# A change to a kernel

A Trainium2 kernel in raw Bass. Each change is traced through the code before it is run; then its result is given, and at the end why.

## The inputs

From the reference program:

~~~python
kernel_name = 'mk_conv_attn_hybrid_d2_conv_nchw256_r4_ddac19'
~~~

The reference program's inputs, by name, type and shape:

~~~text
x: float32 [4, 64, 56, 56]
L0_conv_w1c: float32 [32, 64]
L0_conv_b1c: float32 [32]
L0_conv_w2c: float32 [32, 64]
L0_conv_b2c: float32 [32]
L0_conv_w3c: float32 [64, 64]
L0_conv_b3c: float32 [64]
L0_conv_bn1_g: float32 [32]
L0_conv_bn1_b: float32 [32]
L0_conv_bn1_m: float32 [32]
L0_conv_bn1_v: float32 [32]
L0_conv_cw1: float32 [32, 32]
L0_conv_bn2_g: float32 [32]
L0_conv_bn2_b: float32 [32]
L0_conv_bn2_m: float32 [32]
L0_conv_bn2_v: float32 [32]
L0_conv_cw2: float32 [8, 32]
L0_conv_cw2_b: float32 [8]
L1_attn_att_w: float32 [192]
L1_attn_z_w: float32 [64, 128]
L1_attn_z_b: float32 [64]
L1_attn_r_w: float32 [64, 128]
L1_attn_r_b: float32 [64]
L1_attn_f_w: float32 [64, 128]
L1_attn_f_b: float32 [64]
L1_ffn_Wg: float32 [64, 8]
L1_ffn_bg: float32 [8]
L1_ffn_W1: float32 [8, 64, 256]
L1_ffn_b1: float32 [8, 256]
L1_ffn_W2: float32 [8, 256, 64]
L1_ffn_b2: float32 [8, 64]
~~~

## The kernel

This version passes the check below. Parts that the changes do not touch are left out, as marked.

~~~python
from contextlib import ExitStack
import numpy as np
import concourse.bass as bass
from concourse import mybir
F32 = mybir.dt.float32
F16 = mybir.dt.float16
ALU = mybir.AluOpType
ACT = mybir.ActivationFunctionType
AX = mybir.AxisListType
B, C, H, W = 4, 64, 56, 56
PIX = H * W
PAIRS = B // 2
K, PAD = 7, 3
# ... lines 14 to 16 left out
NQ = 4
ROWS = 8
CH = ROWS * W
NCH = H // ROWS
STEPS = 2 * K
# ... lines 22 to 25 left out
BANK = 512
EPS = 1e-5
def taps(j):
    return j // 2, NQ * (j % 2), NQ if j % 2 == 0 else K - NQ
# ... lines 30 to 42 left out
def conv_prepare(nc, x, consts, tok_c, cst, tok, x1, x2p, x3st):
    with ExitStack() as ctx:
        def sb(name, shape, dt=F32):
            return ctx.enter_context(nc.sbuf_tensor(name, shape, dt))
# ... lines 47 to 57 left out
        half = sb("cp_half", [128, 2])
# ... lines 59 to 83 left out
        with nc.Block() as block:
# ... lines 85 to 93 left out
            def _(pool):
                pool.wait_ge(var_ready, 1)
                pool.tensor_tensor(bnv[:, :], bnv[:, :], half[:, :], ALU.pow).then_inc(rstd_ready, 1)
                pool.wait_ge(var_ready, 2)
                pool.tensor_tensor(rstd[:, :], var[:, :], half[:, :], ALU.pow).then_inc(rstd_ready, 1)
            @block.vector
            def _(v):
# ... lines 101 to 106 left out
                v.tensor_copy(half[:, 0:1], vec("mhalf"))
                v.tensor_copy(half[:, 1:2], vec("mhalf"))
# ... lines 109 to 139 left out
                    v.tensor_scalar(xn[:, t, :], xin[:, t, :], gm[:, t, 0:1], rstd[:, t:t + 1],
                                    ALU.subtract, ALU.mult).then_inc(xn_ready, 1)
                x2v = x2p[:, :].rearrange("p (r c) -> p r c", c=WP)
                x3v = x3st[:, :, 0:PADDED].rearrange("p s (r c) -> p s r c", c=WP)
                LATE = PAD + (NCH - 1) * ROWS
                def sides(first, last):
                    for d in range(PAD):
                        for a, b in ((d, 2 * PAD - d), (WP - 1 - d, WP - 1 - 2 * PAD + d)):
                            v.tensor_copy(x2v[:, first:last, a], x2v[:, first:last, b])
                            ins = v.tensor_copy(x3v[:, :, first:last, a], x3v[:, :, first:last, b])
                    return ins
                v.memset(x3st[:, :, PADDED:STAGE], 0.0)
                v.wait_ge(evac_done, 4 * (NCH - 1))
                link(sides(PAD, LATE))
                for d in range(PAD):
                    v.tensor_copy(x2v[:, d, :], x2v[:, 2 * PAD - d, :])
                    v.tensor_copy(x3v[:, :, d, :], x3v[:, :, 2 * PAD - d, :])
                v.wait_ge(evac_done, 4 * NCH)
                link(sides(LATE, PAD + H))
                for d in range(PAD):
                    v.tensor_copy(x2v[:, HP - 1 - d, :], x2v[:, HP - 1 - 2 * PAD + d, :])
                    v.tensor_copy(x3v[:, :, HP - 1 - d, :], x3v[:, :, HP - 1 - 2 * PAD + d, :])
            @block.scalar
            def _(act):
                act.dma_start(cst[:, :], consts).then_inc(c_in, 16)
                act.wait_ge(c_in, 16)
                act.activation(first[:, :], vec("b1"), ACT.Identity, bias=vec("b2"))
                act.wait_ge(bn_ready, 1)
                x2v = x2p[:, :].rearrange("p (r c) -> p r c", c=WP)
                for k in range(NCH):
                    act.wait_ge(conv_done, k + 1)
                    ps = psx[:, k % 2, :, 0:CH]
                    rows = slice(PAD + k * ROWS, PAD + (k + 1) * ROWS)
                    act.activation(x1[:, k * CH:(k + 1) * CH], ps[:, 0, :], ACT.Identity,
                                   bias=tmp[:, 2:3], scale=tmp[:, 0:1]).then_inc(evac_done, 1)
                    act.activation(x2v[:, rows, PAD:PAD + W], ps[:, 1, :].rearrange("p (r c) -> p r c", c=W),
                                   ACT.Identity, bias=tmp[:, 3:4], scale=tmp[:, 0:1]).then_inc(evac_done, 1)
                    for s in range(2):
                        x3v = x3st[:, s, 0:PADDED].rearrange("p (r c) -> p r c", c=WP)
                        act.activation(x3v[:, rows, PAD:PAD + W],
                                       ps[:, 2 + s, :].rearrange("p (r c) -> p r c", c=W), ACT.Identity,
                                       bias=vec("b3b" if s else "b3a")).then_inc(evac_done, 1)
            @block.tensor
            def _(pe):
                def keep_running(times):
                    for _ in range(times):
                        pe.matmul(psx[:, 1, 3, 0:CH], mat("ident"), cst[:, 0:CH], start=True, stop=True)
                pe.wait_ge(c_in, 16)
                pe.wait_ge(bn_ready, 1)
                pe.transpose(psx[:, 1, 0, 0:128], cwt[:, :], mat("ident")).then_inc(cw_turned, 1)
                keep_running(6)
                pe.wait_ge(moments, 1)
                pe.matmul(psx[:, 0, 0, 0:4], mat("pair_mean"), mom[:, :, :].rearrange("p t m -> p (t m)"),
                          start=True, stop=True).then_inc(grouped, 1)
                keep_running(3)
                for k in range(NCH):
                    if k == 1:
                        pe.wait_ge(cw_copied, 1)
                    if k >= 2:
                        pe.wait_ge(evac_done, 4 * (k - 1))
                    for o, name, i in ((0, "w1", 0), (1, "w2", 0), (2, "w3", 0), (3, "w3", PAIRS)):
                        for t in range(PAIRS):
                            if k == 0 and o == 0:
                                pe.wait_ge(xn_ready, t + 1)
                            part = slice(64 * t, 64 * t + 64)
                            ins = pe.matmul(psx[part, k % 2, o, 0:CH], mat(name, i + t)[:, part],
                                            xn[:, t, k * CH:(k + 1) * CH], start=True, stop=True,
                                            tile_position=(0, 64 * t))
                    ins.then_inc(conv_done, 1)
def conv_main(nc, x, cst, front, win, x3st, x3_dram, x3_sent, conv_out, tres_in, early_added, cout, rden_q):
    with ExitStack() as ctx:
        def sb(name, shape, dt=F32):
            return ctx.enter_context(nc.sbuf_tensor(name, shape, dt))
        def psum(name, shape):
            return ctx.enter_context(nc.psum_tensor(name, shape, F32))
        def sem(name):
            return ctx.enter_context(nc.semaphore(name))
        QCH = CH // NQ
        EXT = QCH // 2
        ND, RING = 3, 18
# ... lines 220 to 226 stand in the diff
        rden = sb("cm_rden", [128, CH])
        ps_hid = psum("cm_ps_hid", [128, B, BANK])
        ps_lg = psum("cm_ps_lg", [128, BANK])
        ps_acc = psum("cm_ps_acc", [128, 2, BANK])
        ps_ev = psum("cm_ps_ev", [128, BANK])
        sub_done = sem("cm_sub_done")
        relu_done = sem("cm_relu_done")
        hid_done = sem("cm_hid_done")
        hrelu_done = sem("cm_hrelu_done")
        logit_done = sem("cm_logit_done")
        logit_out = sem("cm_logit_out")
        run_done = sem("cm_run_done")
        rot_done = sem("cm_rot_done")
        top_done = sem("cm_top_done")
        shift_done = sem("cm_shift_done")
        ev_done = sem("cm_ev_done")
        ext_done = sem("cm_ext_done")
        win_in = [sem(f"cm_win_in{a}") for a in range(2)]
        prod_done = sem("cm_prod_done")
        acc_done = sem("cm_acc_done")
        acc_out = sem("cm_acc_out")
        rden_done = sem("cm_rden_done")
        rden_placed = sem("cm_rden_placed")
        wide_done = sem("cm_wide_done")
        wide_out = sem("cm_wide_out")
        out_done = sem("cm_out_done")
        out_sent = sem("cm_out_sent")
        lanes_done = sem("cm_lanes_done")
        flat_ev_done = sem("cm_flat_ev_done")
        pool_prod_done = sem("cm_pool_prod_done")
        N = NCH * STEPS
        SHIFT_D, SUM_D = 17, 18
        LAST = STEPS - 1
        FIRST_TURN, SECOND_TURN = LAST + 2, LAST + 3
        OUT_D, WIDE_D, MUL_D = LAST + SUM_D + 1, LAST + SUM_D + 2, LAST + SUM_D + 3
        TURNS = range(-1, N - STEPS + MUL_D + 1)
        def mat(name, n=128):
            a = CONV_COLS[name][0]
            return cst[:, a:a + n]
        def vec(name):
            a = CONV_COLS["vec"][0] + VEC[name]
            return cst[:, a:a + 1]
# ... lines 269 to 297 stand in the diff
            return win[:, c % 2, 4 * hs:4 * hs + 4, dy * WP:(dy + ROWS) * WP] \
                .rearrange("p s (r c) -> p s r c", c=WP)[:, :, :, x0:x0 + W]
        def lane_bias(s):
            return vec("cw2b" if taps(s % STEPS)[2] == NQ else "cw2b3")
        tres, xa = tokens_of_front(front), second_window(win)
        with nc.Block() as block:
            @block.sync
            def _(sp):
                def fetch(t, cut, arrived):
                    sp.dma_start(tres[:, t, cut], conv_out[2 * t:2 * t + 2].rearrange("b c n -> (b c) n")[:, cut]) \
                        .then_inc(arrived, 16)
                for b in range(B):
                    dst = bass.AP(tensor=x3_dram.tensor, offset=b * NH * SP * STAGE,
                                  ap=[[STAGE, 4], [SP * STAGE, NH], [4 * STAGE, 2], [1, STAGE]])
                    sp.dma_start(dst, x3st[32 * b:32 * b + 32, :, :]).then_inc(x3_sent, 16)
                sp.wait_ge(x3_sent, 64)
                for i in range(NCH + 2):
                    if i < NCH:
                        if i >= 2:
                            sp.wait_ge(prod_done, (i - 1) * 2 * STEPS)
                        for b in range(B):
                            src = bass.AP(tensor=x3_dram.tensor, offset=b * NH * SP * STAGE + i * (ROWS * WP),
                                          ap=[[1, NQ], [SP * STAGE, NH], [STAGE, SP], [1, WIN]])
                            sp.dma_start(win[32 * b:32 * b + 32, i % 2, :, :], src).then_inc(win_in[i % 2], 16)
                    if 2 <= i < NCH + 1:
                        c = i - 2
                        sp.wait_ge(out_done, c + 1)
                        for r in range(4):
                            dst = bass.AP(tensor=conv_out.tensor, offset=r * PIX + c * CH,
                                          ap=[[C * PIX, B], [SP * PIX, NH], [4 * PIX, 2], [1, CH]])
                            sp.dma_start(dst, cout[32 * r:32 * r + 32, :, :]).then_inc(out_sent, 16)
                        sp.wait_ge(out_sent, (c + 1) * 64)
# ... lines 330 to 336 stand in the diff
                                .then_inc(tres_in[t], 16)
            @block.gpsimd
            def _(pool):
                def sub(s):
                    c, k = divmod(s, STEPS)
                    dy, x0, n = taps(k)
                    if s >= ND:
                        pool.wait_ge(hid_done, s - ND + 1)
                    a = bass.AP(tensor=front, offset=c * CH, ap=[[PIX + PADDED, 128], [0, n], [1, CH]])
                    b = bass.AP(tensor=front, offset=c * (ROWS * WP) + PIX + dy * WP + x0,
                                ap=[[PIX + PADDED, 128], [1, n], [WP, ROWS], [1, W]])
                    pool.tensor_tensor(diff[:, s % ND, 0:n, :].rearrange("p n (r c) -> p n r c", c=W),
                                       a.rearrange("p n (r c) -> p n r c", c=W), b, ALU.subtract).then_inc(sub_done, 1)
                def shift(s):
                    c, k = divmod(s, STEPS)
                    if k == 0:
                        pool.wait_ge(top_done, 2 * c + 2)
                    pool.tensor_tensor(lg[:, s % RING, :], lg[:, s % RING, :], topb[:, :],
                                       ALU.subtract).then_inc(shift_done, 1)
                def product(s, hs):
                    c = s // STEPS
                    pool.wait_ge(win_in[c % 2], 64 * (c // 2 + 1))
                    pool.wait_ge(flat_ev_done, pool_halves(s, hs))
                    halves_free(pool, s, hs)
                    ev = lg[:, s % RING, :].unsqueeze(1).broadcast_to([128, 4, CH])
                    pool.tensor_tensor(halves_of(s)[:, hs, :, 0:CH].rearrange("p s (r c) -> p s r c", c=W),
                                       ev.rearrange("p s (r c) -> p s r c", c=W), window_of(s, hs),
                                       ALU.mult).then_inc(pool_prod_done, 1)
# ... lines 365 to 374 stand in the diff
                pool.tensor_tensor(tres[:, 0, early], tres[:, 0, early], xa[:, 0, early],
                                   ALU.add).then_inc(early_added, 1)
            @block.vector
            def _(v):
                def running(s):
                    c, k = divmod(s, STEPS)
                    v.wait_ge(logit_out, s + 1)
                    if k == 0:
                        if c >= 2:
                            v.wait_ge(rot_done, 2 * (c - 1))
                        v.tensor_scalar(top[:, c % 2, :], ps_lg[:, 0:CH], lane_bias(s), None,
                                        ALU.add).then_inc(run_done, 1)
                    else:
                        v.wait_ge(run_done, s)
                        v.scalar_tensor_tensor(out=top[:, c % 2, :], in0=ps_lg[:, 0:CH], scalar=lane_bias(s),
                                               in1=top[:, c % 2, :], op0=ALU.add, op1=ALU.max).then_inc(run_done, 1)
                def across(c, turn):
                    v.wait_ge(rot_done, 2 * c + turn + 1)
                    if turn == 1 and c >= 1:
                        v.wait_ge(shift_done, c * STEPS)
                    v.tensor_tensor(topb[:, :] if turn else top[:, c % 2, :], ps_lg[:, 0:CH], top[:, c % 2, :],
                                    ALU.max).then_inc(top_done, 1)
                def product(s, hs):
                    c, k = divmod(s, STEPS)
                    if by_pool(s, hs):
                        return
                    if k == 0 and hs == 0:
                        v.wait_ge(win_in[c % 2], 64 * (c // 2 + 1))
                    v.wait_ge(ev_done, s + 1)
                    halves_free(v, s, hs)
                    ev = wide_ev(s).unsqueeze(1).broadcast_to([128, 4, CH])
                    v.tensor_tensor(halves_of(s)[:, hs, :, 0:CH].rearrange("p s (r c) -> p s r c", c=W),
                                    ev.rearrange("p s (r c) -> p s r c", c=W), window_of(s, hs),
                                    ALU.mult).then_inc(prod_done, 1)
                v.memset(hid[96:128, 1, :, :], 0.0).then_inc(lanes_done, 1)
                v.memset(rden_d[:, :, :], 0.0).then_inc(lanes_done, 1)
                for T in TURNS:
                    c = chunk_at(T, MUL_D)
                    if c is not None:
                        v.wait_ge(wide_out, c + 1)
                        v.tensor_tensor(cout[:, :, :], cout[:, :, :],
                                        rden[:, :].unsqueeze(1).broadcast_to([128, 2, CH]),
                                        ALU.mult).then_inc(out_done, 1)
                    c = chunk_at(T, WIDE_D)
                    if c is not None:
                        v.wait_ge(acc_out, c + 1)
                        v.reciprocal(rden_q[:, :, :], rden_q[:, :, :]).then_inc(rden_done, 1)
                    if step_at(T, 2) is not None:
                        running(T - 2)
                    if step_at(T, SUM_D) is not None:
# ... lines 425 to 434 stand in the diff
                    n = taps(s % STEPS)[2]
                    act.wait_ge(sub_done, s + 1)
                    act.activation(diff[:, s % ND, 0:n, :], diff[:, s % ND, 0:n, :], ACT.Relu).then_inc(relu_done, 1)
                def hidden(s):
                    n = 32 * taps(s % STEPS)[2]
                    act.wait_ge(hid_done, s + 1)
                    if s >= 2:
                        act.wait_ge(logit_done, s - 1)
                    act.activation(hid[0:n, s % 2, :, :], ps_hid[0:n, :, 0:CH], ACT.Relu,
                                   bias=vec("t2")[0:n]).then_inc(hrelu_done, 1)
                def logits(s):
                    act.wait_ge(logit_done, s + 1)
                    act.activation(lg[:, s % RING, :], ps_lg[:, 0:CH], ACT.Identity,
# ... lines 448 to 456 stand in the diff
                    halves_free(act, s, 1)
                    act.activation(halves_of(s)[:, :, :, CH:CH + EXT],
                                   lg[:, s % RING, :].rearrange("p (r h n) -> p h r n", h=2, n=EXT),
                                   ACT.Exp).then_inc(ext_done, 1)
                    if by_pool(s, 0) or by_pool(s, 1):
                        act.wait_ge(ext_done, s + 1)
                        act.activation(lg[:, s % RING, :], lg[:, s % RING, :], ACT.Exp).then_inc(flat_ev_done, 1)
                def sums_out(c):
                    act.wait_ge(acc_done, (c + 1) * 2 * STEPS)
                    if c >= 1:
                        act.wait_ge(out_sent, c * 64)
                    act.copy(rden_q[:, :, :], ps_acc[:, :, CH:CH + EXT])
                    act.copy(cout[:, :, :], ps_acc[:, :, 0:CH]).then_inc(acc_out, 1)
                def place(c):
                    act.wait_ge(rden_done, c + 1)
                    if c == 0:
                        act.wait_ge(lanes_done, 2)
                    else:
                        act.wait_ge(wide_done, c)
                    for q in range(NQ):
                        part = slice(32 * q, 32 * q + 32)
                        ins = act.copy(rden_d[part, q, :], rden_q[part, :, :].rearrange("p h n -> p (h n)"))
                    ins.then_inc(rden_placed, 1)
                def widened(c):
                    act.wait_ge(wide_done, c + 1)
                    if c >= 1:
                        act.wait_ge(out_done, c)
                    act.copy(rden[:, :], ps_lg[:, 0:CH]).then_inc(wide_out, 1)
                for T in TURNS:
                    if step_at(T, SUM_D) is not None:
                        exp_wide(T - SUM_D)
                    if step_at(T, -1) is not None:
                        front_relu(T + 1)
                    c = chunk_at(T, WIDE_D)
                    if c is not None:
                        place(c)
                    if step_at(T, SUM_D) is not None:
                        exp_ext(T - SUM_D)
                    if step_at(T, 0) is not None:
                        hidden(T)
                    if c is not None:
                        widened(c)
                    c = chunk_at(T, OUT_D)
                    if c is not None:
                        sums_out(c)
                    if step_at(T, 1) is not None:
                        logits(T - 1)
            @block.tensor
            def _(pe):
                def hidden(s):
                    n = taps(s % STEPS)[2]
                    if s >= 1:
                        pe.wait_ge(hrelu_done, s)
                    pe.wait_ge(relu_done, s + 1)
                    for q in range(n):
                        for b in range(B):
                            rows = slice(32 * b, 32 * b + 32)
                            ins = pe.matmul(ps_hid[32 * q:32 * q + 32, b, 0:CH], mat("cw1")[rows, 32 * b:32 * b + 32],
                                            diff[rows, s % ND, q, :], start=True, stop=True,
                                            tile_position=(32 * b, 32 * q))
                    ins.then_inc(hid_done, 1)
                def logits(s):
                    c, k = divmod(s, STEPS)
                    pe.wait_ge(hrelu_done, s + 1)
                    if s >= 1:
                        pe.wait_ge(run_done, s)
                    if k < 2 and c >= 1:
                        pe.wait_ge(top_done, 2 * (c - 1) + k + 1)
                    if s == 1:
                        pe.wait_ge(lanes_done, 1)
                    for b in range(B):
                        ins = pe.matmul(ps_lg[32 * b:32 * b + 32, 0:CH], mat("cw2", 32), hid[:, s % 2, b, :],
                                        start=True, stop=True, tile_position=(0, 32 * b))
                    ins.then_inc(logit_done, 1)
                def rotate(c, turn):
                    pe.wait_ge(run_done, min(N, (c + 1) * STEPS + turn))
                    if turn == 1:
                        pe.wait_ge(top_done, 2 * c + 1)
                    pe.matmul(ps_lg[:, 0:CH], mat("rot1" if turn else "rot2"), top[:, c % 2, :], start=True,
                              stop=True).then_inc(rot_done, 1)
                def widen(c, T):
                    pe.wait_ge(run_done, min(N, T - 1))
                    pe.wait_ge(rden_placed, c + 1)
                    pe.matmul(ps_lg[:, 0:CH], mat("tap_sum_all"), rden_d[:, :, :].rearrange("p q n -> p (q n)"),
                              start=True, stop=True).then_inc(wide_done, 1)
                    pe.wait_ge(wide_out, c + 1)
                def sums(s, hs):
                    c, k = divmod(s, STEPS)
                    if hs == 0:
                        if k == 0 and c >= 1:
                            pe.wait_ge(acc_out, c)
                        pe.wait_ge(ext_done, s + 1)
                    if by_pool(s, hs):
                        pe.wait_ge(pool_prod_done, pool_halves(s, hs))
                    else:
                        pe.wait_ge(prod_done, vector_halves(s, hs))
                    for r in range(4):
                        ins = pe.matmul(ps_acc[32 * r:32 * r + 32, hs, 0:CH + EXT], mat("tap_in", 32),
                                        halves_of(s)[:, hs, r, :], start=(k == 0), stop=(k == STEPS - 1),
                                        tile_position=(0, 32 * r))
                    ins.then_inc(acc_done, 1)
                for T in TURNS:
                    if step_at(T, 0) is not None:
                        hidden(T)
                    if step_at(T, SUM_D + 1) is not None:
# ... lines 562 to 568 stand in the diff
                        widen(c, T)
                    if step_at(T, 1) is not None:
# ... lines 571 to 576 stand in the diff
GROUP = 4
NG = -(-NT // GROUP)
E, HID = 8, 256
HT = E * HID // 128
EP = E // 2
BACK = 13
TOK_COLS, TOK_N = columns([
    ("ident", 128), ("centre", 128), ("drop", 128), ("wx", 3 * 128), ("wa", 3 * C), ("den", 128), ("fold", C), ("tap_sum_all", 128), ("tvec", 12)])
FFN_COLS, FFN_N = columns([
    ("w1", E * HID), ("w2", HT * C), ("b1", HT), ("b2", EP), ("wg", 2 * E), ("bg", 2 * E), ("rank", 2 * E),
    ("spread", 2 * EP * 128)])
TVEC = {n: i for i, n in enumerate(["keep", "one", "wa", "wb", "wc", "bz", "br", "bf"])}
def tokens_of_front(front):
    return front[:, 0:PAIRS * PIX].rearrange("p (t n) -> p t n", t=PAIRS)
def second_window(win):
    return win[:, 1, :, :].rearrange("p s n -> p (s n)")[:, 0:PAIRS * PIX].rearrange("p (t n) -> p t n", t=PAIRS)
def columns_of(k):
    return slice(k * CH, (k + 1) * CH) if isinstance(k, int) else bass.ds(k * CH, CH)
def tile_tokens(n):
    return TT if n < NT - 1 else LAST
def group_tiles(g):
    return range(GROUP * g, min(NT, GROUP * (g + 1)))
def attention(nc, tok, tres, xa, xhat, xT, xs, vh, vl, wa, attn, early_added, tres_in, t1_dram, in_t, rden_dram,
              conv_out, cout, rden_q):
    with ExitStack() as ctx:
        def sb(name, shape, dt=F32):
            return ctx.enter_context(nc.sbuf_tensor(name, shape, dt))
        def psum(name, shape):
            return ctx.enter_context(nc.psum_tensor(name, shape, F32))
        def sem(name):
            return ctx.enter_context(nc.semaphore(name))
        QT = 4
        HALF_KEYS = (NT - 1) // 2 * TT
        KEYS = HALF_KEYS // 4
        LOW = HALF_KEYS + LAST
        END = slice(HALF_KEYS, LOW)
        STRETCH = 96
        PARTS = 8
        MAXIMA = NT * PARTS
        SPREAD, SPREAD_LOW = 16 * 6, 16 * 3
        BLOCK_AT, INVERT_AT = 1, 13
        RB, TURN_BANK, PROJECT_BANK = 3, 1, 2
        BACK_AFTER = 3
        DP, DN = 16, CH // 16
        NP = 3
        prob = sb("at_prob", [128, NP, 2, CH])
        prob_last = sb("at_prob_last", [128, CH])
        mpart = sb("at_mpart", [TT, NT, PARTS])
        mtop = sb("at_mtop", [TT, QT])
        mrow = sb("at_mrow", [QT, TT], F16)
        proj = sb("at_proj", [128, 2 * C])
        proj_first = sb("at_proj_first", [128, 2 * C])
        ones_row = sb("at_ones_row", [2, STRETCH], F16)
        vbias = sb("at_vbias", [128, 1])
        rden = sb("at_rden", [128, CH])
        halves = sb("at_halves", [DP, 2, DN])
        den = sb("at_den", [DP, DN])
        var = sb("at_var", [128, PAIRS, 2 * NT])
        rstd = sb("at_rstd", [128, PAIRS, 2 * NT])
        mhalf = sb("at_mhalf", [128, 2 * NT])
        flat = attn[:, :, :].rearrange("p b n -> p (b n)")
        sq = flat[:, 0:NT * 128].rearrange("p (n c) -> p n c", c=128)
        hi = [attn[:, B - PAIRS + t, :].bitcast(F16)[:, 0:PIX] for t in range(PAIRS)]
        lo = [attn[:, B - PAIRS + t, :].bitcast(F16)[:, PIX:2 * PIX] for t in range(PAIRS)]
        stage = flat[:, 0:2 * CH].rearrange("p (a n) -> p a n", a=2)
        moved_half = flat[:, 2 * CH:4 * CH].rearrange("p (a n) -> p a n", a=2)
        ps_s = psum("at_ps_s", [128, 2, 2, BANK])
        ps_m = psum("at_ps_m", [128, RB, BANK])
        ps_a = psum("at_ps_a", [128, BANK])
        SL = (NT + 1) // 2
        LAG = 2
        folded = sem("at_folded")
        proj_set = sem("at_proj_set")
        ones_set = sem("at_ones_set")
        added = sem("at_added")
        lanes_zero = sem("at_lanes_zero")
        lanes_inverted = sem("at_lanes_inverted")
        lanes_placed = sem("at_lanes_placed")
        widened = sem("at_widened")
        last_out = sem("at_last_out")
# ... lines 657 to 706 left out
        def steps(eng, body):
            assert NCH % 2 == 1
            for b in range(B):
                body(b, 0, b * NCH, b % 2)
                body(b, 1, b * NCH + 1, (b + 1) % 2)
                with eng.Fori(0, (NCH - 3) // 2) as pair:
# ... lines 713 to 754 left out
        def group_columns(g):
            tiles = group_tiles(g)
            return slice(tiles[0] * TT, tiles[0] * TT + sum(tile_tokens(n) for n in tiles))
        def first_bank(k):
            return ps_s[:, k % 4 // 2, k % 2, 0:CH]
        with nc.Block() as block:
            @block.sync
            def _(sp):
# ... lines 763 to 777 left out
                def stack(t):
# ... lines 779 to 789 left out
                    for i in range(2):
                        b = 2 * t + i
                        for half in range(2):
                            keys = slice(half * HALF_KEYS, (half + 1) * HALF_KEYS)
                            sp.dma_start(xs[64 * half:64 * half + C - 1, b, 0:HALF_KEYS],
# ... lines 795 to 798 left out
                        for half in range(2):
                            keys = slice(half * HALF_KEYS, (half + 1) * HALF_KEYS)
                            sp.dma_start(xs[64 * half:64 * half + 64, b, LOW:PIX],
# ... lines 802 to 869 left out
            def _(pe):
# ... lines 871 to 873 left out
                def turn(t, g):
# ... lines 875 to 885 left out
                def turn_back(t, g):
# ... lines 887 to 889 left out
                    elif g >= 2:
# ... lines 891 to 904 left out
                def rough_scores(b, q, i, j):
                    e = rough_range(b, q)[j]
                    a, part = divmod(e, PARTS)
                    kb, half = divmod(part, 2)
                    if j >= RB:
                        pe.wait_ge(rough_max, b * MAXIMA + e - RB + 1)
                    elif j == TURN_BANK and i > 0:
                        pe.wait_ge(top_half, i)
                    elif j == PROJECT_BANK and i > 0 and before(b, q, 1)[0] < B - 1:
                        pe.wait_ge(vl_done, i + NCH)
                    w = query_rows(a)
                    rows = slice(64 * half, 64 * half + 64)
                    queries = vh[rows, b, a * TT:a * TT + w]
                    n = rough_columns(e)
                    pe.matmul(ps_m[0:w, j % RB, 0:n], queries, xs[rows, b, kb * KEYS:kb * KEYS + n], start=True, stop=True,
                              tile_position=(64 * half, 0)).then_inc(rough_done, 1)
                def scores(m, k, n, par, s, part):
# ... lines 922 to 924 left out
                    if s == SL - 1:
                        half = vl if part else vh
                        ins = pe.matmul(bank[0:LAST, 0, :], xs[:, m, END], half[:, m, columns_of(k)],
                                        start=(part == 0), stop=(part == 1))
                    else:
                        for h, half in enumerate((vh, vl)):
                            for a in range(2):
                                rows = slice(64 * a, 64 * a + 64)
                                at = part * LOW + s * TT
                                ins = pe.matmul(bank[:, a, :], xs[rows, m, at:at + TT], half[rows, m, columns_of(k)],
# ... lines 935 to 937 left out
                def sums(m, n, s, a):
                    if a == 0:
                        if s == 0 and isinstance(n, int) and n == 0:
                            pe.wait_ge(prob_zero, 1)
                        elif s == 0:
# ... lines 943 to 957 left out
                for g in range(NG + 2):
                    if g < NG - 2:
                        turn(0, g)
# ... lines 961 to 967 left out
                    if NG - 2 <= g < NG:
                        turn(0, g)
# ... lines 970 to 978 left out
                def body(b, q, i, par):
# ... lines 980 to 990 left out
                    for s in range(SL):
# ... lines 992 to 997 left out
                        elif attend and s == 1 and i > 1:
# ... lines 999 to 1010 left out
                        if not attend:
                            if s == 0:
                                pe.wait_ge(vl_done, NCH)
                            if s < NG:
                                turn(1, s)
# ... lines 1016 to 1030 left out
            def _(act):
# ... lines 1032 to 1039 left out
                def body(b, q, i, par):
# ... lines 1041 to 1043 left out
                    for s in range(SL):
                        if s == BLOCK_AT and step not in ((0, 0), (0, 1)):
                            block_out(i - 2, par)
                        if step != (0, 0):
# ... lines 1048 to 1051 left out
                            elif NP <= s < SL - 1:
                                act.wait_ge(sum_done, n * SL + s - NP + 1)
                            elif s < NP and step != (0, 1):
# ... lines 1055 to 1091 left out
                width = CH // NQ
                for lane in range(NQ):
# ... lines 1094 to 1228 left out
def gates_and_experts(nc, tok, ffn_c, wa, xhat, xT, attn, tres, in_t, t1_dram, rden_dram, total, out):
    with ExitStack() as ctx:
        def sb(name, shape, dt=F32):
            return ctx.enter_context(nc.sbuf_tensor(name, shape, dt))
# ... lines 1233 to 1358 left out
        def tokens_of(g):
            tiles = group_tiles(g)
            return tiles[0] * TT, sum(tile_tokens(n) for n in tiles)
        def order(ep):
            return [((2 * ep + a) * 2 + h, a, h) for h in range(2) for a in range(2)]
        def units(eng, body):
            for u in range(2 * NCH):
                body(*divmod(u, NCH), u, divmod(u - 1, NCH) if u else None)
            for b in range(2, B):
                body(b, 0, b * NCH, (b - 1, NCH - 1))
                with eng.Fori(0, NCH // 2) as pair:
# ... lines 1370 to 1372 left out
        with nc.Block() as block:
# ... lines 1374 to 1405 left out
            def _(pe):
                def gate_input(n):
# ... lines 1408 to 1410 left out
                    elif n == 3 * PLAIN:
                        pe.wait_ge(w_out, NG)
                    elif n >= 4 and n < 3 * PLAIN:
# ... lines 1414 to 1432 left out
                def turn(t, g):
# ... lines 1434 to 1439 left out
                    elif g >= 2:
# ... lines 1441 to 1446 left out
                def turn_back(t, g):
# ... lines 1448 to 1450 left out
                    elif g >= 1:
                        pe.wait_ge(back_out, t * NG + g)
                    elif t > 0:
# ... lines 1454 to 1476 left out
                for i in range(FRONT):
# ... lines 1478 to 1483 left out
                    if 0 <= i - TURN_D < NG:
                        turn(0, i - TURN_D)
# ... lines 1486 to 1491 left out
                def aside(u, p):
# ... lines 1493 to 1498 left out
                    if u in (SECOND_AT, SECOND_AT + 1) and p % 2 == 0 and 4 * (u - SECOND_AT) + p // 2 < NG:
                        turn(1, 4 * (u - SECOND_AT) + p // 2)
# ... lines 1501 to 1507 left out
                def outer(j, b, k, u, before):
# ... lines 1509 to 1513 left out
                    elif j % HP2 == 0 and mixed(b, k) and ep == 1:
                        pe.wait_ge(part_done, u * EP)
                        pe.wait_ge(w_out, 2 * NG)
                    elif j % HP2 == 0:
# ... lines 1518 to 1533 left out
                def body(b, k, u, before):
# ... lines 1535 to 1547 left out
                    for ep in range(EP):
# ... lines 1549 to 1555 left out
                        elif before:
                            weights(*before, u - 1, EP - 1)
                        for j in group:
                            if ep > 0:
                                outer(j - HP2, b, k, u, before)
                            elif before:
# ... lines 1562 to 1580 left out
            def _(act):
                def tanh(t, k, j):
# ... lines 1583 to 1586 left out
                    elif j == 0 and t == 1 and k == EARLY:
# ... lines 1588 to 1874 left out
def token_constants(w):
# ... lines 1876 to 1911 left out
    for i in range(2):
        for e in range(E):
            for half in (0, 32):
                m[half + i * E + e, i, e // 2, e % 2, :] = 1.0
# ... lines 1916 to 1927 left out
def build(nc, x, conv_c, tok_c, ffn_c, out):
# ... lines 1929 to 1932 left out
    with ExitStack() as whole:
        def sb(name, shape):
            return whole.enter_context(nc.sbuf_tensor(name, shape, F32))
# ... lines 1936 to 1942 left out
        rden_q = sb("rden_q", [128, 2, CH // NQ // 2])
# ... lines 1944 to 1955 left out
        with nc.sbuf_tensor("attn", [128, B, PIX], F32) as attn:
            with nc.sbuf_tensor("vh", [128, B, PIX], F16) as vh, nc.sbuf_tensor("vl", [128, B, PIX], F16) as vl:
# ... lines 1958 to 1961 left out
def conv_constants(w):
# ... lines 1963 to 1991 left out
    lanes = [(b, q, h) for b in range(B) for q in range(NQ) for h in range(NH)]
    put("tap_in", np.array([[float(p == (b, p[1], h)) for b in range(B) for h in range(NH)] for p in lanes], f))
    for turn in (1, 2):
        put(f"rot{turn}", np.array([[float(p == (b, (q + turn) % NQ, h)) for b, q, h in lanes] for p in lanes], f))
# ... lines 1996 to 2003 left out
    rows["cw2b3"] = np.where(np.array([q for b, q, h in lanes]) < NQ - 1, rows["cw2b"], f(-1.0e30))
# ... lines 2005 to 2022 left out
~~~

## The check

Each version is built for the chip and then run in the instruction-level simulator with its race detector on. The run must end, and the outputs must be finite and agree with the reference within bounds. A version can fail by a data race, a semaphore race, a deadlock, NaN or inf, wrong values, a read of memory that it has not written, or a refusal by the build. The simulator fills memory that was never written with NaN and refuses most reads of bytes that still belong to an earlier tile. The race detector takes semaphore waits and drains, with what follows from them, as order. Queue order serves between TensorE's matmuls and transposes, except in the row-tile case below; on another engine it does not order a compute instruction's write after an earlier compute instruction's read, whatever the distance. It also counts as data races, when nothing orders them, two engines on one PSUM bank and 32-partition quadrant, reads included; two matmuls from different row tiles of one tiling mode into one bank and quadrant; and two Pool instructions in which different Q7 cores both read or both write the same 16 partitions, the cores being counted from each operand's start partition. A wait on an engine's compute instruction covers its earlier compute instructions. Most reads of SBUF or PSUM bytes last written under another tensor's name are refused, padding included.

## Change 1, to the kernel above

~~~diff
--- before.py
+++ after.py
@@ -220,7 +220,7 @@
         diff = sb("cm_diff", [128, ND, NQ, CH])
         hid = sb("cm_hid", [128, 2, B, CH])
         lg = sb("cm_lg", [128, RING, CH])
-        prod = sb("cm_prod", [128, 2, NQ, CH + EXT])
+        prod = sb("cm_prod", [128, 2, 2, NQ, CH + EXT])
         top = sb("cm_top", [128, 2, CH])
         topb = sb("cm_topb", [128, CH])
         rden_d = sb("cm_rden_d", [128, NQ, QCH])
@@ -269,29 +269,38 @@
         def step_at(T, d):
             return T - d if 0 <= T - d < N else None
         def chunk_at(T, d):
+            if d == SECOND_TURN and T == N + 1:
+                return NCH - 1
             c, k = divmod(T - d, STEPS)
+            if d == SECOND_TURN and c == NCH - 1:
+                return None
             return c if k == 0 and 0 <= c < (NCH - 1 if d in (WIDE_D, MUL_D) else NCH) else None
-        D0 = N - STEPS
+        D0, W0 = N - STEPS, N - SUM_D
         SHIFTS_AHEAD = 6
         spare = diff[:, :, :, :].rearrange("p d q n -> p (d q n)")[:, 0:2 * NQ * (CH + EXT)] \
             .rearrange("p (h q n) -> p h q n", h=2, q=NQ)
+        EARLY_HALVES = [(W0, 1), (W0 + 1, 1)]
         def by_pool(s, hs):
-            return s >= D0 and (2 * (s - D0) + hs) % 3 == 1
+            half = 2 * (s - D0) + hs
+            return (s, hs) in EARLY_HALVES or half >= 4 and half % 3 == 1
         def pool_halves(s, hs):
-            return sum(by_pool(t, h) for t in range(D0, N) for h in range(2) if (t, h) <= (s, hs))
+            return sum(by_pool(t, h) for t in range(W0, N) for h in range(2) if (t, h) <= (s, hs))
         def vector_halves(s, hs):
             return 2 * s + hs + 1 - pool_halves(s, hs)
         def halves_of(s):
-            return spare if s >= D0 and (s - D0) % 2 == 0 else prod
+            if s < D0:
+                return prod[:, s % 2]
+            turn = (s - D0) % 3
+            return prod[:, (D0 + turn - 1) % 2] if turn else spare
         def wide_ev(s):
-            return ps_hid[:, s % B, 0:CH] if s >= D0 else ps_ev[:, 0:CH]
+            return ps_hid[:, s % B, 0:CH] if s >= W0 else ps_ev[:, 0:CH]
         def halves_free(eng, s, hs):
             if s == D0:
                 eng.wait_ge(hid_done, N)
             elif s > D0:
+                eng.wait_ge(acc_done, 2 * (s - 3) + hs + 1)
+            elif s >= 2:
                 eng.wait_ge(acc_done, 2 * (s - 2) + hs + 1)
-            elif s >= 1:
-                eng.wait_ge(acc_done, 2 * (s - 1) + hs + 1)
         def window_of(s, hs):
             c, k = divmod(s, STEPS)
             dy, x0, _ = taps(k)
@@ -330,7 +339,8 @@
                     if i == NCH:
                         sp.wait_ge(sub_done, N)
                         sp.wait_ge(hid_done, N)
-                        sp.wait_ge(prod_done, (NCH - 1) * 2 * STEPS)
+                        sp.wait_ge(prod_done, vector_halves(D0 - 1, 1))
+                        sp.wait_ge(pool_prod_done, len(EARLY_HALVES))
                         for t in range(PAIRS):
                             fetch(t, slice(0, PIX - CH), tres_in[t])
                             sp.dma_start(xa[:, t, :], x[2 * t:2 * t + 2].rearrange("b c h w -> (b c) (h w)")) \
@@ -365,10 +375,13 @@
                 for T in range(-1, N + SHIFT_D + SHIFTS_AHEAD):
                     if step_at(T, -1) is not None:
                         sub(T + 1)
+                    if T - SHIFT_D == D0:
+                        for half in EARLY_HALVES:
+                            product(*half)
                     if step_at(T, SHIFT_D) is not None:
                         shift(T - SHIFT_D)
                     for hs in range(2):
-                        if by_pool(T - SHIFT_D - SHIFTS_AHEAD, hs):
+                        if T - SHIFT_D - SHIFTS_AHEAD >= D0 and by_pool(T - SHIFT_D - SHIFTS_AHEAD, hs):
                             product(T - SHIFT_D - SHIFTS_AHEAD, hs)
                 early = slice(0, PIX - CH)
                 pool.wait_ge(tres_in[0], 32)
@@ -425,10 +438,12 @@
                         product(T - SUM_D, 0)
                     for turn, d in ((1, SECOND_TURN), (0, FIRST_TURN)):
                         c = chunk_at(T, d)
-                        if c is not None:
+                        if c is not None and (turn == 0 or c < NCH - 1):
                             across(c, turn)
                     if step_at(T, SUM_D) is not None:
                         product(T - SUM_D, 1)
+                    if chunk_at(T, SECOND_TURN) == NCH - 1:
+                        across(NCH - 1, 1)
             @block.scalar
             def _(act):
                 def front_relu(s):
@@ -448,9 +463,11 @@
                                    bias=lane_bias(s)).then_inc(logit_out, 1)
                 def exp_wide(s):
                     act.wait_ge(shift_done, s + 1)
-                    if s >= D0 + B:
+                    if s >= W0 + B:
                         act.wait_ge(prod_done, vector_halves(s - B, 1))
-                    elif 1 <= s < D0:
+                    elif s == W0:
+                        act.wait_ge(hrelu_done, N)
+                    elif 1 <= s < W0:
                         act.wait_ge(prod_done, 2 * s)
                     act.activation(wide_ev(s), lg[:, s % RING, :], ACT.Exp).then_inc(ev_done, 1)
                 def exp_ext(s):
@@ -562,7 +579,7 @@
                         sums(T - SUM_D - 1, 1)
                     for turn, d in ((1, SECOND_TURN), (0, FIRST_TURN)):
                         c = chunk_at(T, d)
-                        if c is not None:
+                        if c is not None and (turn == 0 or c < NCH - 1):
                             rotate(c, turn)
                     c = chunk_at(T, WIDE_D)
                     if c is not None:
@@ -571,6 +588,8 @@
                         logits(T - 1)
                     if step_at(T, SUM_D) is not None:
                         sums(T - SUM_D, 0)
+                    if chunk_at(T, SECOND_TURN) == NCH - 1:
+                        rotate(NCH - 1, 1)
 TT = 128
 NT = -(-PIX // TT)
 LAST = PIX - (NT - 1) * TT
~~~

### Trace

1. Hunks in order.
- `prod` becomes [128, 2, 2, NQ, CH + EXT], adding a slot dimension.
- `chunk_at` moves the last chunk's second turn to T == N + 1. `W0`, `EARLY_HALVES`, `by_pool`, `pool_halves`, `halves_of`, `wide_ev` and `halves_free` change (prod/spare slots, ps_hid banks, waits on acc_done).
- Sync: the xa fetch waits on prod_done and pool_prod_done with new counts.
- Pool: two early products come before shift(84), and the late loop gains a guard.
- Vector: across(6, 1) moves to the end of its turn.
- Scalar: exp_wide has new waits.
- Tensor: rotate(6, 1) moves to the end of its turn.

2. Constants: NCH 7, STEPS 14, N 98, CH 448, EXT 56, D0 84, W0 80, SHIFT_D 17, SUM_D 18, FIRST_TURN 15, SECOND_TURN 16, WIDE_D 33. Chunk 6's first turn is at T = 84 + 15 = 99, and its second now also at T = 99. At T = 100 the division gives c = 6 and the new line returns None. Chunk 5 keeps T = 85 and 86. Inside the turn loop at T = 99, turn 1 is skipped by `c < NCH - 1` and turn 0 runs, so each rotate and across is issued once.

3. Space. prod grows by 2·4·504·4 = 16128 bytes. conv_main's own tensors come to: diff 21504, hid 14336, lg 32256, prod 32256, top 3584, topb 1792, rden_d 1792, rden 1792, total 109312. The outer allocations are partly left out. A printed comparison helps: attention runs under attn 50176 plus vh and vl 25088 each, with its own prob 10752 and about 7.6 KB of smaller tensors, near 118.7 KB above the shared set. conv_main stays about 9.4 KB below that. Its extra cst, with roughly 1870 columns (7.5 KB), still fits under it. The full total cannot be formed; no overflow is shown, though room is limited.

4. Slots. For s < 84, `prod[:, s % 2]`; then 84 spare, 85 prod 0, 86 prod 1, 87 spare, up to 97 (turn 1) prod 0. Does each reuse wait for its last reader? At s = 2, hs 0: acc_done 1, which is sums(0, 0). At s = 83, hs 1: 164, sums(81, 1). At s = 85: previous user 82, wait 2·82 + hs + 1. At s = 86: user 83, likewise. At s = 87: user 84, likewise. s = 0 and 1 have fresh slots. s = 84 waits hid_done 98, after the last reader of diff. The PE issues (s, 0), (s, 1), (s+1, 0), so acc_done counts match 2s + hs + 1. exp_ext takes hs = 1, covering both halves. Columns 0:448 and 448:504 are both written before sums reads 504. Spare needs 4032 of 5376 columns.

5. Pool counting. Early: (80, 1), (81, 1). Late halves 4, 7, 10, ... 25 give (86, 0), (87, 1), (89, 0), (90, 1), (92, 0), (93, 1), (95, 0), (96, 1). Never two in one step, so flat_ev_done, incremented once per such step, equals pool_halves: 80→1, 81→2, 86→3. Pool issue order matches. vector_halves: (80, 0) 161, (80, 1) 161, (81, 0) 162, (82, 0) 163, (83, 1) 166. All follow the vector's real increments.

6. Could the early products deadlock? Pool reaches them at T = 101, before shift(84) and after shift(83), which has no top_done wait because k = 13. product(80, 1) needs win_in[1] ≥ 192 (loads i = 1, 3, 5), flat_ev_done 1 (ACT T = 98) and acc_done 158 (sums(78, 1)). product(81, 1) needs flat 2 (ACT T = 99) and acc_done 160 (sums(79, 1), PE T = 98, fed by Vector T = 97). None waits on anything behind Pool.

7. T = 99 on PE: sums(80, 1) waits pool_prod_done 1; rotate(6, 0) waits run_done 98; sums(81, 0) waits prod_done 162 and ext_done 82; rotate(6, 1) waits top_done 13. Vector: running(97), product(81, 0), across(6, 0), across(6, 1). product(81, 0) needs ev_done 82 from ACT T = 99 and acc_done 159, already issued on PE at T = 98. across(6, 1) needs rot_done 14 and shift_done 84, which is shift(83), ahead of the early products. Then shift(84) gets top_done 14. No cycle appears.

8. Data around the turns. ps_lg: rotate(6, 0) follows logit_out 98 through run_done 98; rotate(6, 1) follows across(6, 0). The next writer is widen(5) at T = 103. Its run_done wait saturates at 98 and would not cover across(6, 1). It also waits rden_placed 6, which follows rden_done 6, a Vector reciprocal issued after across(6, 1); that wait covers earlier Vector work. topb is protected from chunk 5's shifts by shift_done 84.

9. ps_hid as exp target from 80. exp_wide(80) writes bank 0 after hrelu_done 98, so PE's last writes and ACT's last read are complete. Steps 81 to 83 take banks 1 to 3, untouched since. exp_wide(84) returns to bank 0 after prod_done 161, precisely product(80, 0), the only PSUM reader there. exp_wide(85) waits 162, product(81, 0). exp_wide(88) waits 168, product(84, 1). The Trainium skill's bank rule is met, with ACT and Vector on different banks. ps_ev is used only up to 79, still under `prod_done, 2 * s`.

10. lg. flat exp overwrites slots 80 % 18 = 8 and 9 in place after ext_done, which covers exp_wide's read too. Would later logits overwrite them under Pool's read? The next users would be steps 98 and 99, which do not exist. shift(84) writes slot 12. Pool operands are SBUF only and start at partition 0, so each core keeps its own partitions; GpSimd never touches ps_hid.

11. SP: xa overwrites win[:, 1], read by chunk 5. The waits 166 on prod_done and 2 on pool_prod_done cover all 28 halves. Window 0 reuse at i = 6 waits 140, all Vector halves of chunk 4. Late Pool halves read window 0. The late loop's guard stops s = 80 and 81 being issued again at T = 103 and 104. Late example: product(86, 0) at Pool T = 109 waits acc_done 167, independent of sums(86, 0), which waits for it with count 3.

12. sums_out(5) at T = 102 waits 168 = sums(83, 1), with ACT's exp_wide(84) ahead of it needing shift_done 85. exp_ext(82) waits acc_done 162, which is sums(80, 1), fed by Pool's product(80, 1).

13. Weighing: no fault was found. The riskiest new access is exp_wide's reuse of ps_hid for steps 80 to 83, closed by `act.wait_ge(hrelu_done, N)`. Next is the earlier topb write, closed by `v.wait_ge(shift_done, c * STEPS)`. Residual doubt is the unseen SBUF total. The forecast is a pass.

Verdict before the run: it passes the check (chance of passing: 88 in 100).

### Result

The version passed the check. It also gave the right result on a Trainium2 chip.

## Why change 1 passed

A near version failed with a data race:

~~~text
RaceCondition: Single-core race (core 0)
WRITE(cm_ps_hid) without proper synchronization with prior op READ(cm_ps_hid) which is Activation instruction #517, but this WRITE is only synchronized with Activation instructions through #514.
Prior Instruction I-2790 : ACT Activation wait:S[cm_logit_done]>=96 out=[dt.float32@cm_hid_set+1792:[[3584, 96], [1, 1792]]] in=[dt.float32@cm_ps_hid_set:[[2048, 96], [512, 4], [1, 448]], dt.float32@cst_set+1865:[[1872, 96], [1, 1]], 1, 0] func=ActivationFunctionType.Relu  update:S[cm_hrelu_done]++1
[cut]
~~~

From that version to this one:

~~~diff
--- before.py
+++ after.py
@@ -466,4 +466,6 @@
                     if s >= W0 + B:
                         act.wait_ge(prod_done, vector_halves(s - B, 1))
+                    elif s == W0:
+                        act.wait_ge(hrelu_done, N)
                     elif 1 <= s < W0:
                         act.wait_ge(prod_done, 2 * s)
~~~

It could most easily have broken where the hidden layer's PSUM becomes the home of the exponentials. `wide_ev` now returns `ps_hid[:, s % B, 0:CH]` from step W0 = 80. `exp_wide(80)` writes bank 0 at T = 98, one turn after the activation of `hidden(97)` has read all four banks. Both run on ACT, and the check does not take that queue's order as ordering a write after a read. This rule comes from the check's description and the message.

`act.wait_ge(hrelu_done, N)` closes it: count 98 is reached only when the last hidden ReLU completes. That ReLU itself waited on `hid_done`, so the TensorE writes are complete too. Banks 1 to 3 follow behind the same wait.

The near version lacks only this branch, so step 80 takes neither `s >= W0 + B` nor `1 <= s < W0`, and waits on no reader of `ps_hid`. Its message names a WRITE of `cm_ps_hid` against the READ by Activation #517, with ordering only through #514. The wait `S[cm_logit_done]>=96` fits `act.wait_ge(logit_done, s - 1)` at s = 97, and the update is `cm_hrelu_done`. The writer's step is not printed; it is likely `exp_wide(80)`.

From step 84 on, `vector_halves(s - B, 1)` guards each bank's reuse. The version also gave the right result on the chip; no chip run of the near version is shown.

The trace in hindsight. The forecast was right. Step 9 decided it: it names `hrelu_done` 98 as covering both TensorE's last writes and ACT's last read, which is the hazard in the near version's message.

These two statements are false. Step 7 says acc_done 159 is "already issued on PE at T = 98"; 159 is `sums(79, 0)`, issued at T = 79 + 18 = 97. It is still earlier, so the absence of a cycle stands. Step 3 says "about 7.6 KB of smaller tensors"; the printed ones add up to 7212 bytes, so the attention sum is 118316 and the gap 9004 bytes.

Step 3 also rested on left-out outer allocations. The pass settles that doubt about space.

To carry over. When a change makes a PSUM tensor of a finished stage the target of a later stage's writes, check that a wait or an explicit drain orders the first write after the completion of the last reader, even if both are ScalarE activations. Check the boundary step separately: it can fall between the branches that hold the waits.
